# A change to a kernel

A Trainium2 kernel in Tile for eight cores. Each change is traced through the code before it is run; then its result is given, and at the end why.

## The inputs

From the reference program:

~~~python
kernel_name = 'mk_audio_tower_d1_tok_audfeat768_r4_c40f69'
~~~

The reference program's inputs, by name, type and shape, before any split over the cores:

~~~text
x: bfloat16 [64, 256, 192]
L0_tok_Wq: bfloat16 [8, 16]
L0_tok_bq: bfloat16 [8]
L0_tok_Wkv: bfloat16 [16, 16]
L0_tok_bkv: bfloat16 [8]
L0_attn_Wq: bfloat16 [192, 768]
L0_attn_Wk: bfloat16 [192, 192]
L0_attn_Wv: bfloat16 [192, 192]
L0_attn_Wo: bfloat16 [768, 192]
L0_ffn_in_weight: bfloat16 [768, 192]
L0_ffn_in_bias: bfloat16 [768]
L0_ffn_out_weight: bfloat16 [768, 192]
~~~

## The kernel

This version passes the check below.

~~~python
import numpy as np
import ml_dtypes
from concourse import mybir
import concourse.bass as bass
BF = mybir.dt.bfloat16
F32 = mybir.dt.float32
A = mybir.AluOpType
AF = mybir.ActivationFunctionType
X = mybir.AxisListType.X
N_LOC, D, T, HID = 8, 192, 128, 768
NH, NKV, HD = 12, 3, 64
ATTN_SCALE = float((HD * 4 / 12) ** (-0.5))
TOK_SCALE = float(1.0 / np.sqrt(np.float32(D)))
GN = 4
def input_shard_spec():
    return {"x": (("core_a", "core_b", "hbm"), None, None)}
def _tables():
    p = np.arange(128)
    ident = np.eye(128, dtype=np.float32)
    same = (p[:, None] // 8) == (p[None, :] // 8)
    mask = np.where(same, 0.0, -1e30).astype(np.float32)
    bd = ((p[:, None] // 16) == np.arange(8)[None, :]).astype(np.float32)
    inv = 1.0 / (10000.0 ** (np.arange(0, HD, 2, dtype=np.float32) / HD))
    fr = np.outer(np.arange(T, dtype=np.float32), inv.astype(np.float32)).astype(np.float32)
    cos, sin = np.cos(fr), np.sin(fr)
    ck = np.concatenate([cos, cos], 1)
    sk = np.concatenate([sin, -sin], 1)
    cq = np.concatenate([ck, ck], 1).T
    sq = np.concatenate([-sk, -sk], 1).T
    sel = np.zeros((128, 24), np.float32)
    sel[:24] = np.eye(24)
    oh = (p[:, None] % 8 == np.arange(8)[None, :]).astype(np.float32)
    ones = np.ones((128, 1), np.float32)
    parts = [sel, bd, oh, ones, ident, mask, cq, sq, ck, sk]
    offs, o = [], 0
    for a in parts:
        offs.append((o, o + a.shape[1]))
        o += a.shape[1]
    return np.concatenate(parts, 1).astype(ml_dtypes.bfloat16), offs, offs[5][1]
def kernel(tc, ins, outs):
    nc = tc.nc
    V, S, P, PE = nc.vector, nc.scalar, nc.gpsimd, nc.tensor
    x, out = ins["x"], outs[0]
    tab, offs, split = _tables()
    cst = nc.inline_tensor(tab, name="cst_tab")
    from contextlib import ExitStack
    with ExitStack() as es:
        cp = es.enter_context(tc.sbuf_pool(name="const", bufs=1))
        wk = es.enter_context(tc.sbuf_pool(name="work", bufs=2))
        ps = es.enter_context(tc.psum_pool(name="ps", bufs=4))
        pbig = es.enter_context(tc.psum_pool(name="pbig", bufs=2))
        def bank(shape, dt=F32):
            return ps.tile(shape, dt, name="mm", tag="mm")
        wsmall = cp.tile([24, 16], BF, name="wsmall")
        nc.sync.dma_start(out=wsmall[0:8, :], in_=ins["L0_tok_Wq"][:, :])
        nc.scalar.dma_start(out=wsmall[8:24, :], in_=ins["L0_tok_Wkv"][:, :])
        ct = cp.tile([128, split], BF, name="ct")
        nc.sync.dma_start(out=ct[:], in_=cst[:, 0:split])
        xs = cp.tile([128, N_LOC, 2, D], BF, name="xs")
        def load_x(a, b):
            nc.sync.dma_start(out=xs[:, a:b], in_=x[a:b].rearrange("n (h p) d -> p n h d", h=2))
        b_b = cp.tile([128, 2, 8], BF, name="b_b")
        nc.scalar.dma_start(out=b_b[:, 0], in_=ins["L0_tok_bq"][None, :].broadcast_to([128, 8]))
        nc.scalar.dma_start(out=b_b[:, 1], in_=ins["L0_tok_bkv"][None, :].broadcast_to([128, 8]))
        load_x(0, 1)
        load_x(1, 2)
        load_x(2, 4)
        wq = cp.tile([96, 2, HID], BF, name="wq")
        nc.scalar.dma_start(out=wq[:], in_=ins["L0_attn_Wq"][:, :].rearrange("(c p) f -> p c f", c=2))
        wkv = cp.tile([96, 2, 384], BF, name="wkv")
        nc.scalar.dma_start(out=wkv[:, :, 0:192], in_=ins["L0_attn_Wk"][:, :].rearrange("(c p) f -> p c f", c=2))
        nc.scalar.dma_start(out=wkv[:, :, 192:384], in_=ins["L0_attn_Wv"][:, :].rearrange("(c p) f -> p c f", c=2))
        ct2 = cp.tile([128, tab.shape[1] - split], BF, name="ct2")
        nc.scalar.dma_start(out=ct2[:], in_=cst[:, split:])
        load_x(4, 8)
        wo = cp.tile([128, 6, D], BF, name="wo")
        nc.scalar.dma_start(out=wo[:], in_=ins["L0_attn_Wo"][:, :].rearrange("(p c) f -> p c f", p=128))
        win = cp.tile([128, 6, D], BF, name="win")
        nc.scalar.dma_start(out=win[:], in_=ins["L0_ffn_in_weight"][:, :].rearrange("(p c) f -> p c f", p=128))
        wout = cp.tile([128, 6, D], BF, name="wout")
        nc.scalar.dma_start(out=wout[:], in_=ins["L0_ffn_out_weight"][:, :].rearrange("(p c) f -> p c f", p=128))
        binr = cp.tile([128, 6], BF, name="binr")
        nc.scalar.dma_start(out=binr[:], in_=ins["L0_ffn_in_bias"][:].rearrange("(p c) -> p c", p=128))
        sel, bd, oh, ones, ident, mask = [ct[:, a:b] for a, b in offs[:6]]
        cq, sq, ck, sk = [ct2[:, a - split:b - split] for a, b in offs[6:]]
        eps = cp.tile([128, 1], F32, name="eps")
        V.memset(eps[:], 1e-5)
        S.preload_act_table_set("natural_log_exp_and_others")
        bw_ps = bank([128, 24])
        wrep = cp.tile([24, 8, 16], BF, name="wrep")
        V.tensor_copy(wrep[:], wsmall[:, :][:, None, :].broadcast_to([24, 8, 16]))
        PE.matmul(bw_ps[:], lhsT=wrep[:].rearrange("p b t -> p (b t)"), rhs=sel[0:24, :], start=True, stop=True)
        bdqk = cp.tile([128, 2, 64], BF, name="bdqk")
        bdv = cp.tile([128, 64], BF, name="bdv")
        bdm = bd[:, :, None].broadcast_to([128, 8, 8])
        for j, (dst, sc) in enumerate(((bdqk[:, 0], TOK_SCALE), (bdqk[:, 1], 1.0), (bdv[:], 1.0))):
            V.scalar_tensor_tensor(dst.rearrange("p (b s) -> p b s", s=8),
                                   bw_ps[:, j * 8:(j + 1) * 8][:, None, :].broadcast_to([128, 8, 8]),
                                   sc, bdm, A.mult, A.mult)
        bqs = cp.tile([128, 8, 8], F32, name="bqs")
        V.tensor_scalar(bqs[:], b_b[:, 0][:, None, :].broadcast_to([128, 8, 8]), TOK_SCALE, None, A.mult)
        bcf = cp.tile([128, 2], F32, name="bcf")
        bsel = cp.tile([128, 2, 8], F32, name="bsel")
        V.tensor_tensor(bsel[:], b_b[:], oh[:, None, :].broadcast_to([128, 2, 8]), A.mult)
        V.tensor_reduce(bcf[:], bsel[:], X, A.add)
        V.tensor_scalar(bcf[:, 0:1], bcf[:, 0:1], TOK_SCALE, None, A.mult)
        h_all = cp.tile([128, N_LOC, D], BF, name="h_all")
        h2 = cp.tile([128, N_LOC, D], BF, name="h2")
        rcp = cp.tile([128, N_LOC, NH], F32, name="rcp")
        t1 = cp.tile([128, 6, N_LOC, T], BF, name="t1")
        t2 = cp.tile([128, 6, N_LOC, T], BF, name="t2")
        kT = cp.tile([128, N_LOC, 2, NKV, T], BF, name="kT")
        va = cp.tile([128, N_LOC, NKV, 65], BF, name="va")
        V.memset(va[:, :, :, 64:65], 1.0)
        z2T = cp.tile([97, 2, N_LOC, T], BF, name="z2T")
        o_sb = cp.tile([128, N_LOC, D], BF, name="o_sb")
        every = cp.tile([128, 8, N_LOC, D], BF, name="every")
        winT = cp.tile([97, 2, HID], BF, name="winT")
        mhalf = cp.tile([128, 1], F32, name="mhalf")
        P.memset(mhalf[:], -0.5)
        def ln_stats(src):
            st = wk.tile([128, 6], F32, name="st", bufs=4)
            mv = wk.tile([128, 2], F32, name="mv", bufs=6)
            V.bn_stats(st[:], src)
            V.bn_aggr(mv[:], st[:])
            return mv
        def ln_transpose(z, dst, rows=96):
            tp = bank([96, 2, T], BF)
            for c in range(2):
                PE.transpose(tp[:, c], z[:, c * 96:(c + 1) * 96], ident)
            V.tensor_copy(dst, tp[:])
        ctx = [dict() for _ in range(N_LOC)]
        def a1(n):
            c_ = ctx[n]
            qk = bank([96, 2, 2, 128])
            for hf in range(2):
                for c in range(2):
                    PE.matmul(qk[:, c, hf], lhsT=xs[:, n, hf, c * 96:(c + 1) * 96],
                              rhs=bdqk[:].rearrange("p a b -> p (a b)"), start=True, stop=True)
            qT = wk.tile([96, 2, 128], BF, name="qT", bufs=4)
            kTt = wk.tile([96, 2, 128], BF, name="kTt", bufs=4)
            qk4 = qk[:].rearrange("p c h f -> p (c h) f")
            V.tensor_tensor(qT[:].rearrange("p c (h f) -> p (c h) f", h=2), qk4[:, :, 0:64],
                            bqs[0:96].rearrange("p b s -> p (b s)")[:, None, :].broadcast_to([96, 4, 64]), A.add)
            S.copy(kTt[:].rearrange("p c (h f) -> p (c h) f", h=2), qk4[:, :, 64:128])
            qv = bank([128, 2, D])
            for hf in range(2):
                for w, wgt in enumerate((bdqk[:, 0], bdv[:])):
                    PE.matmul(qv[hf * 64:(hf + 1) * 64, w], lhsT=wgt, rhs=xs[:, n, hf], start=True, stop=True)
            q = wk.tile([128, D], BF, name="q", bufs=5)
            v = wk.tile([128, D + 1], BF, name="v", bufs=5)
            S.activation(q[:], qv[:, 0], AF.Identity, bias=bcf[:, 0:1])
            S.activation(v[:, 0:D], qv[:, 1], AF.Identity, bias=bcf[:, 1:2])
            P.memset(v[:, D:D + 1], 1.0)
            c_.update(qT=qT, kTt=kTt, q=q, v=v)
        def a2(n):
            c_ = ctx[n]
            L = bank([128, T])
            PE.matmul(L[:], lhsT=ident, rhs=mask, start=True, stop=False)
            for c in range(2):
                PE.matmul(L[:], lhsT=c_["qT"][:, c], rhs=c_["kTt"][:, c], start=False, stop=c == 1)
            nm = wk.tile([128, 1], BF, name="nm", bufs=4)
            V.tensor_reduce(nm[:], L[:], X, A.max, negate=True)
            c_.update(nm=nm)
        def a3(n):
            c_ = ctx[n]
            LT = bank([128, T])
            PE.matmul(LT[:], lhsT=ident, rhs=mask, start=True, stop=False)
            for c in range(2):
                PE.matmul(LT[:], lhsT=c_["kTt"][:, c], rhs=c_["qT"][:, c], start=False, stop=False)
            PE.matmul(LT[:], lhsT=c_["nm"][:].broadcast_to([128, 128]), rhs=ident, start=False, stop=True)
            pT = wk.tile([128, T], BF, name="pT", bufs=4)
            S.activation(pT[:], LT[:], AF.Exp)
            c_.update(pT=pT)
        def a4(n):
            c_ = ctx[n]
            av = bank([128, D + 1])
            rc = wk.tile([128, 1], F32, name="rc", bufs=4)
            PE.matmul(av[:], lhsT=c_["pT"][:], rhs=c_["v"][:], start=True, stop=True)
            V.reciprocal(rc[:], av[:, D:D + 1])
            V.scalar_tensor_tensor(h_all[:, n], av[:, 0:D], rc[:], c_["q"][:], A.mult, A.add)
            mv = ln_stats(h_all[:, n])
            rs = wk.tile([128, 1], F32, name="rs", bufs=4)
            S.activation(rs[:], mv[:, 1:2], AF.Ln, bias=eps[:])
            S.activation(rs[:], rs[:], AF.Exp, scale=-0.5)
            z = wk.tile([128, D], BF, name="z", bufs=4)
            P.tensor_scalar(z[:], h_all[:, n], mv[:, 0:1], rs[:], A.subtract, A.mult)
            c_.update(z=z)
        def a5(n):
            c_ = ctx[n]
            zT = wk.tile([96, 2, T], BF, name="zT", bufs=4)
            ln_transpose(c_["z"], zT[:])
            c_.update(zT=zT)
        def b1(n):
            c_ = ctx[n]
            zT = c_["zT"]
            kv = bank([128, 384])
            for c in range(2):
                PE.matmul(kv[:], lhsT=zT[:, c], rhs=wkv[:, c], start=c == 0, stop=c == 1)
            kb = wk.tile([128, NKV, HD], BF, name="kb", bufs=3)
            S.copy(kb[:], kv[:, 0:192].rearrange("p (g d) -> p g d", g=NKV))
            S.copy(va[:, n, :, 0:64], kv[:, 192:384].rearrange("p (g d) -> p g d", g=NKV))
            qp = pbig.tile([128, 6, T], F32, name="qp", tag="sc")
            for c in range(6):
                for cc in range(2):
                    PE.matmul(qp[:, c], lhsT=wq[:, cc, c * 128:(c + 1) * 128], rhs=zT[:, cc], start=cc == 0, stop=cc == 1)
            qb = wk.tile([128, 6, T], BF, name="qb", bufs=3)
            S.copy(qb[:], qp[:])
            k1 = wk.tile([128, NKV, HD], BF, name="k1", bufs=3)
            k2 = wk.tile([128, NKV, HD], BF, name="k2", bufs=3)
            kr = wk.tile([128, NKV, 160], BF, name="kr", bufs=3)
            P.tensor_tensor(k1[:], kb[:], ck[:, None, :].broadcast_to([128, NKV, HD]), A.mult)
            for a in range(2):
                b = 1 - a
                P.tensor_tensor(k2[:, :, a * 32:(a + 1) * 32], kb[:, :, b * 32:(b + 1) * 32],
                                sk[:, None, a * 32:(a + 1) * 32].broadcast_to([128, NKV, 32]), A.mult)
            V.tensor_tensor(kr[:, :, 0:128].rearrange("p m (c d) -> p m c d", c=2),
                            k1[:, :, None, :].broadcast_to([128, NKV, 2, HD]),
                            k2[:, :, None, :].broadcast_to([128, NKV, 2, HD]), A.add)
            V.tensor_tensor(kr[:, :, 128:160], k1[:, :, 0:32], k2[:, :, 0:32], A.add)
            V.tensor_tensor(t1[:, :, n], qb[:], cq[:, None, :].broadcast_to([128, 6, T]), A.mult)
            (P if n % 2 else V).tensor_tensor(t2[:, :, n], qb[:], sq[:, None, :].broadcast_to([128, 6, T]), A.mult)
            c_.update(kr=kr)
        def b2(n):
            kr = ctx[n]["kr"]
            kp = bank([128, 2, NKV, T], BF)
            for w in range(2):
                for kvh in range(NKV):
                    PE.transpose(kp[:, w, kvh], kr[:, kvh, w * 32:w * 32 + 128], ident)
            V.tensor_copy(kT[:, n], kp[:])
        tts = (t1, t2)
        def exp_scores(dst, src):
            S.activation(dst, src, AF.Exp, scale=ATTN_SCALE)
        def score_mm(dst, n, kvh, w, last):
            for par in range(2):
                r = slice(par * 64, par * 64 + 64)
                PE.matmul(dst[:, par], lhsT=kT[r, n, w, kvh],
                          rhs=tts[w][r, 2 * kvh:2 * kvh + 2, n], start=w == 0, stop=last)
        def fast_scores(pe_t, units):
            sp = pbig.tile([128, 2, len(units), 2 * T], F32, name="sc", tag="sc")
            for u, (n, kvh) in enumerate(units):
                for w in range(2):
                    score_mm(sp[:, :, u], n, kvh, w, w == 1)
            exp_scores(pe_t[:].rearrange("p a u j k -> p a u (j k)"), sp[:])
        def safe_scores(pe_t, units):
            for u, (n, kvh) in enumerate(units):
                nmh = wk.tile([128, 2, 2], BF, name="nmh")
                mp = pbig.tile([128, 2, 512], F32, name="sc_m", tag="sc")
                for j in range(2):
                    for w in range(2):
                        for par in range(2):
                            r = slice(par * 64, par * 64 + 64)
                            PE.matmul(mp[:, par, j * T:(j + 1) * T], lhsT=tts[w][r, 2 * kvh + j, n],
                                      rhs=kT[r, n, w, kvh], start=w == 0, stop=w == 1)
                V.tensor_reduce(nmh[:], mp[:, :, 0:2 * T].rearrange("p a (j k) -> p a j k", j=2), X, A.max, negate=True)
                sp = pbig.tile([128, 2, 512], F32, name="sc_s", tag="sc")
                for w in range(2):
                    score_mm(sp[:, :, 0:2 * T], n, kvh, w, False)
                for par in range(2):
                    for j in range(2):
                        PE.matmul(sp[:, par, j * T:(j + 1) * T],
                                  lhsT=nmh[:, par, j:j + 1].broadcast_to([128, 128]), rhs=ident,
                                  start=False, stop=j == 1)
                exp_scores(pe_t[:, :, u].rearrange("p a j k -> p a (j k)"), sp[:, :, 0:2 * T])
        UNITS = [(n, kvh) for n in range(N_LOC) for kvh in range(NKV)]
        def c1(tiles, scores, keep):
            for a in tiles:
                pe_t = wk.tile([128, 2, 2, 2, T], BF, name="pe_t", bufs=5)
                scores(pe_t, UNITS[2 * a:2 * a + 2])
                keep[a] = pe_t
        def c2(n, pts):
            osb = wk.tile([128, NH, HD], BF, name="osb", bufs=3)
            for hh in range(2):
                op = bank([128, 6, 65])
                for k in range(6):
                    h = hh * 6 + k
                    kvh, j, par = h // 4, (h % 4) // 2, h % 2
                    u = n * NKV + kvh
                    PE.matmul(op[:, k], lhsT=pts[u // 2][:, par, u % 2, j], rhs=va[:, n, kvh], start=True, stop=True)
                hs = slice(hh * 6, hh * 6 + 6)
                V.reciprocal(rcp[:, n, hs], op[:, :, 64])
                V.tensor_tensor(osb[:, hs], op[:, :, 0:64], rcp[:, n, hs][:, :, None].broadcast_to([128, 6, 64]), A.mult)
            ctx[n].update(osb=osb)
        def c3(n):
            otp = bank([128, 6, T], BF)
            of = ctx[n]["osb"][:].rearrange("p a d -> p (a d)").rearrange("p (m c) -> p c m", c=6)
            for c in range(6):
                PE.transpose(otp[:, c], of[:, c], ident)
            ot = wk.tile([128, 6, T], BF, name="ot", bufs=3)
            S.copy(ot[:], otp[:])
            ctx[n].update(ot=ot)
        def c4(n):
            ot = ctx[n]["ot"]
            wp = bank([128, D])
            for c in range(6):
                PE.matmul(wp[:], lhsT=ot[:, c], rhs=wo[:, c], start=c == 0, stop=c == 5)
            V.tensor_tensor(h2[:, n], h_all[:, n], wp[:], A.add)
            mv = ln_stats(h2[:, n])
            rs = wk.tile([128, 1], F32, name="rs2", bufs=4)
            P.tensor_scalar(rs[:], mv[:, 1:2], 1e-5, None, A.add)
            P.tensor_tensor(rs[:], rs[:], mhalf[:], A.pow)
            z = wk.tile([128, D], BF, name="z2", bufs=4)
            P.tensor_scalar(z[:], h2[:, n], mv[:, 0:1], rs[:], A.subtract, A.mult)
            ctx[n].update(z2=z)
        def c5(n):
            ln_transpose(ctx[n]["z2"], z2T[0:96, :, n])
        def safe_attention(ns):
            keep = {}
            c1(sorted({(n * NKV + k) // 2 for n in ns for k in range(NKV)}), safe_scores, keep)
            for n in ns:
                c2(n, keep)
                c3(n)
                c4(n)
                c5(n)
        def out_of_range(g):
            r = rcp[:, g * GN:(g + 1) * GN].rearrange("p n h -> p (n h)")
            ext = wk.tile([128, 2], F32, name="ext")
            bad = wk.tile([128, 1], BF, name="bad")
            V.tensor_reduce(ext[:, 0:1], r, X, A.max)
            V.tensor_reduce(ext[:, 1:2], r, X, A.min)
            V.tensor_scalar(ext[:, 1:2], ext[:, 1:2], 1e-30, None, A.is_lt)
            V.scalar_tensor_tensor(bad[:], ext[:, 0:1], 1e20, ext[:, 1:2], A.is_gt, A.max)
            bp = bank([128, 1])
            PE.matmul(bp[:], lhsT=bad[:].broadcast_to([128, 128]), rhs=ones, start=True, stop=True)
            fl = cp.tile([1, 1], mybir.dt.int32, name=f"fl{g}")
            V.tensor_copy(fl[:], bp[0:1, :])
            return nc.values_load(fl[0:1, 0:1], min_val=0, max_val=128)
        def ffn_prep():
            for half in range(2):
                tp = bank([96, 6, 128], BF)
                for c in range(6):
                    PE.transpose(tp[:, c], win[:, c, half * 96:(half + 1) * 96], ident)
                V.tensor_copy(winT[0:96, half], tp[:].rearrange("p c f -> p (c f)"))
            bp = bank([6, 128], BF)
            PE.transpose(bp[:], binr[:], ident)
            brow = cp.tile([6, 128], BF, name="brow")
            V.tensor_copy(brow[:], bp[:])
            nc.sync.dma_start(out=winT[96:97, 0].rearrange("p (c f) -> p c f", c=6), in_=brow[:])
            P.memset(winT[96:97, 1], 0.0)
            P.memset(z2T[96:97], 1.0)
        def f1(n0):
            ns = slice(n0, n0 + 2)
            hs = wk.tile([128, 6, 2, T], BF, name="hs", bufs=2)
            for c0, cn in ((0, 4), (4, 2)):
                hp = pbig.tile([128, cn, 2 * T], F32, name="hp", tag="sc")
                for k in range(cn):
                    c = c0 + k
                    for cc in range(2):
                        PE.matmul(hp[:, k], lhsT=winT[:, cc, c * 128:(c + 1) * 128], rhs=z2T[:, cc, ns],
                                  start=cc == 0, stop=cc == 1)
                S.activation(hs[:, c0:c0 + cn].rearrange("p c n t -> p c (n t)"), hp[:], AF.Gelu)
            ctx[n0].update(hs=hs)
        def f2(n0):
            hs = ctx[n0]["hs"]
            for i in range(2):
                n = n0 + i
                fp = bank([128, D])
                for c in range(6):
                    PE.matmul(fp[:], lhsT=hs[:, c, i], rhs=wout[:, c], start=c == 0, stop=c == 5)
                V.tensor_tensor(o_sb[:, n], h2[:, n], fp[:], A.add)
        def send(n0, n1):
            with tc.collective(replica_groups=[list(range(8))], shared_outs=[every[:, :, n0:n1]], sems=1) as cc:
                (recv,) = cc.sems
                cc.remote_dma_broadcast_einops(every[:, :, n0:n1], o_sb[:, n0:n1], remote_sem=recv,
                                               repeat="R p n f -> S p R n f")
                cc.wait_inc(recv, 16, acquire=[every[:, :, n0:n1]])
            ov = out[:, :, :].rearrange("(r n) p f -> p r n f", r=8)
            for r in range(8):
                nc.sync.dma_start(out=ov[:, r, n0:n1], in_=every[:, r, n0:n1])
        def run(stages, ticks, offset=0):
            for t in ticks:
                for lag, fn in stages:
                    n = t - lag
                    if 0 <= n < N_LOC:
                        fn(n)
        engines = {mybir.EngineType.PE}
        pts, flags = {}, {}
        def sc(n):
            c1(([n // 2 * 3, n // 2 * 3 + 1] if n % 2 == 0 else [n // 2 * 3 + 2]), fast_scores, pts)
        def avn(n):
            c2(n, pts)
            if n % GN == GN - 1:
                flags[n // GN] = out_of_range(n // GN)
        stages = [(4, c5), (3, c4), (2, c3), (1, avn), (0, sc)]
        with tc.manual_schedule(engines=engines):
            run([(6, b2), (5, b1), (4, a5), (3, a4), (2, a3), (1, a2), (0, a1)], range(N_LOC + 6))
            ffn_prep()
            run(stages, range(N_LOC + 4))
        for g in range(2):
            with tc.If(flags[g] != 0):
                safe_attention(range(g * GN, g * GN + GN))
            f1(4 * g)
            f2(4 * g)
            send(4 * g, 4 * g + 2)
            f1(4 * g + 2)
            f2(4 * g + 2)
            send(4 * g + 2, 4 * g + 4)
~~~

## The check

Each version is built for the chip and then run in the instruction-level simulator with its race detector on. The run must end, and the outputs must be finite and agree with the reference within bounds. A version can fail by a data race, a semaphore race, a deadlock, NaN or inf, wrong values, a read of memory that it has not written, or a refusal by the build. The simulator fills memory that was never written with NaN and refuses most reads of bytes that still belong to an earlier tile. Tile gives a tile its slot at its first write; tiles of one tag take their slots in the order in which the code first writes them, while other ready work may be reordered; a deadlock over slots is found when the kernel is built. The race detector takes semaphore waits and drains, with what follows from them, as order. Queue order serves between TensorE's matmuls and transposes, except in the row-tile case below; on another engine it does not order a compute instruction's write after an earlier compute instruction's read, whatever the distance. It also counts as data races, when nothing orders them, two engines on one PSUM bank and 32-partition quadrant, reads included; two matmuls from different row tiles of one tiling mode into one bank and quadrant; and two Pool instructions in which different Q7 cores both read or both write the same 16 partitions, the cores being counted from each operand's start partition. A wait on an engine's compute instruction covers its earlier compute instructions. Most reads of SBUF or PSUM bytes last written under another tensor's name are refused, padding included.

## Change 1, to the kernel above

~~~diff
--- before.py
+++ after.py
@@ -106,7 +106,7 @@
         V.tensor_scalar(bcf[:, 0:1], bcf[:, 0:1], TOK_SCALE, None, A.mult)
         h_all = cp.tile([128, N_LOC, D], BF, name="h_all")
         h2 = cp.tile([128, N_LOC, D], BF, name="h2")
-        rcp = cp.tile([128, N_LOC, NH], F32, name="rcp")
+        rcp = cp.tile([128, N_LOC, NH + 1], F32, name="rcp")
         t1 = cp.tile([128, 6, N_LOC, T], BF, name="t1")
         t2 = cp.tile([128, 6, N_LOC, T], BF, name="t2")
         kT = cp.tile([128, N_LOC, 2, NKV, T], BF, name="kT")
@@ -153,32 +153,31 @@
             S.activation(v[:, 0:D], qv[:, 1], AF.Identity, bias=bcf[:, 1:2])
             P.memset(v[:, D:D + 1], 1.0)
             c_.update(qT=qT, kTt=kTt, q=q, v=v)
-        def a2(n):
-            c_ = ctx[n]
-            L = bank([128, T])
-            PE.matmul(L[:], lhsT=ident, rhs=mask, start=True, stop=False)
-            for c in range(2):
-                PE.matmul(L[:], lhsT=c_["qT"][:, c], rhs=c_["kTt"][:, c], start=False, stop=c == 1)
-            nm = wk.tile([128, 1], BF, name="nm", bufs=4)
-            V.tensor_reduce(nm[:], L[:], X, A.max, negate=True)
-            c_.update(nm=nm)
-        def a3(n):
-            c_ = ctx[n]
+        def a2(n, safe=False):
+            c_ = ctx[n]
+            nm = None
+            if safe:
+                L = bank([128, T])
+                PE.matmul(L[:], lhsT=ident, rhs=mask, start=True, stop=False)
+                for c in range(2):
+                    PE.matmul(L[:], lhsT=c_["qT"][:, c], rhs=c_["kTt"][:, c], start=False, stop=c == 1)
+                nm = wk.tile([128, 1], BF, name="nm", bufs=2)
+                V.tensor_reduce(nm[:], L[:], X, A.max, negate=True)
             LT = bank([128, T])
             PE.matmul(LT[:], lhsT=ident, rhs=mask, start=True, stop=False)
             for c in range(2):
-                PE.matmul(LT[:], lhsT=c_["kTt"][:, c], rhs=c_["qT"][:, c], start=False, stop=False)
-            PE.matmul(LT[:], lhsT=c_["nm"][:].broadcast_to([128, 128]), rhs=ident, start=False, stop=True)
+                PE.matmul(LT[:], lhsT=c_["kTt"][:, c], rhs=c_["qT"][:, c], start=False, stop=not safe and c == 1)
+            if safe:
+                PE.matmul(LT[:], lhsT=nm[:].broadcast_to([128, 128]), rhs=ident, start=False, stop=True)
             pT = wk.tile([128, T], BF, name="pT", bufs=4)
             S.activation(pT[:], LT[:], AF.Exp)
             c_.update(pT=pT)
         def a4(n):
             c_ = ctx[n]
             av = bank([128, D + 1])
-            rc = wk.tile([128, 1], F32, name="rc", bufs=4)
             PE.matmul(av[:], lhsT=c_["pT"][:], rhs=c_["v"][:], start=True, stop=True)
-            V.reciprocal(rc[:], av[:, D:D + 1])
-            V.scalar_tensor_tensor(h_all[:, n], av[:, 0:D], rc[:], c_["q"][:], A.mult, A.add)
+            V.reciprocal(rcp[:, n, NH:NH + 1], av[:, D:D + 1])
+            V.scalar_tensor_tensor(h_all[:, n], av[:, 0:D], rcp[:, n, NH:NH + 1], c_["q"][:], A.mult, A.add)
             mv = ln_stats(h_all[:, n])
             rs = wk.tile([128, 1], F32, name="rs", bufs=4)
             S.activation(rs[:], mv[:, 1:2], AF.Ln, bias=eps[:])
@@ -262,21 +261,22 @@
                                   lhsT=nmh[:, par, j:j + 1].broadcast_to([128, 128]), rhs=ident,
                                   start=False, stop=j == 1)
                 exp_scores(pe_t[:, :, u].rearrange("p a j k -> p a (j k)"), sp[:, :, 0:2 * T])
-        UNITS = [(n, kvh) for n in range(N_LOC) for kvh in range(NKV)]
-        def c1(tiles, scores, keep):
-            for a in tiles:
-                pe_t = wk.tile([128, 2, 2, 2, T], BF, name="pe_t", bufs=5)
-                scores(pe_t, UNITS[2 * a:2 * a + 2])
-                keep[a] = pe_t
-        def c2(n, pts):
+        def c1(n, scores):
+            pts = []
+            for kvs in ((0, 1), (2,)):
+                pe_t = wk.tile([128, 2, len(kvs), 2, T], BF, name=f"pe_t{len(kvs)}", bufs=3)
+                scores(pe_t, [(n, kvh) for kvh in kvs])
+                pts.append(pe_t)
+            ctx[n].update(pts=pts)
+        def c2(n):
+            pts = ctx[n]["pts"]
             osb = wk.tile([128, NH, HD], BF, name="osb", bufs=3)
             for hh in range(2):
                 op = bank([128, 6, 65])
                 for k in range(6):
                     h = hh * 6 + k
                     kvh, j, par = h // 4, (h % 4) // 2, h % 2
-                    u = n * NKV + kvh
-                    PE.matmul(op[:, k], lhsT=pts[u // 2][:, par, u % 2, j], rhs=va[:, n, kvh], start=True, stop=True)
+                    PE.matmul(op[:, k], lhsT=pts[kvh // 2][:, par, kvh % 2, j], rhs=va[:, n, kvh], start=True, stop=True)
                 hs = slice(hh * 6, hh * 6 + 6)
                 V.reciprocal(rcp[:, n, hs], op[:, :, 64])
                 V.tensor_tensor(osb[:, hs], op[:, :, 0:64], rcp[:, n, hs][:, :, None].broadcast_to([128, 6, 64]), A.mult)
@@ -304,16 +304,8 @@
             ctx[n].update(z2=z)
         def c5(n):
             ln_transpose(ctx[n]["z2"], z2T[0:96, :, n])
-        def safe_attention(ns):
-            keep = {}
-            c1(sorted({(n * NKV + k) // 2 for n in ns for k in range(NKV)}), safe_scores, keep)
-            for n in ns:
-                c2(n, keep)
-                c3(n)
-                c4(n)
-                c5(n)
-        def out_of_range(g):
-            r = rcp[:, g * GN:(g + 1) * GN].rearrange("p n h -> p (n h)")
+        def out_of_range():
+            r = rcp[:].rearrange("p n h -> p (n h)")
             ext = wk.tile([128, 2], F32, name="ext")
             bad = wk.tile([128, 1], BF, name="bad")
             V.tensor_reduce(ext[:, 0:1], r, X, A.max)
@@ -322,7 +314,7 @@
             V.scalar_tensor_tensor(bad[:], ext[:, 0:1], 1e20, ext[:, 1:2], A.is_gt, A.max)
             bp = bank([128, 1])
             PE.matmul(bp[:], lhsT=bad[:].broadcast_to([128, 128]), rhs=ones, start=True, stop=True)
-            fl = cp.tile([1, 1], mybir.dt.int32, name=f"fl{g}")
+            fl = cp.tile([1, 1], mybir.dt.int32, name="fl")
             V.tensor_copy(fl[:], bp[0:1, :])
             return nc.values_load(fl[0:1, 0:1], min_val=0, max_val=128)
         def ffn_prep():
@@ -367,31 +359,34 @@
             ov = out[:, :, :].rearrange("(r n) p f -> p r n f", r=8)
             for r in range(8):
                 nc.sync.dma_start(out=ov[:, r, n0:n1], in_=every[:, r, n0:n1])
-        def run(stages, ticks, offset=0):
-            for t in ticks:
-                for lag, fn in stages:
-                    n = t - lag
-                    if 0 <= n < N_LOC:
-                        fn(n)
-        engines = {mybir.EngineType.PE}
-        pts, flags = {}, {}
-        def sc(n):
-            c1(([n // 2 * 3, n // 2 * 3 + 1] if n % 2 == 0 else [n // 2 * 3 + 2]), fast_scores, pts)
-        def avn(n):
-            c2(n, pts)
-            if n % GN == GN - 1:
-                flags[n // GN] = out_of_range(n // GN)
-        stages = [(4, c5), (3, c4), (2, c3), (1, avn), (0, sc)]
-        with tc.manual_schedule(engines=engines):
-            run([(6, b2), (5, b1), (4, a5), (3, a4), (2, a3), (1, a2), (0, a1)], range(N_LOC + 6))
-            ffn_prep()
-            run(stages, range(N_LOC + 4))
-        for g in range(2):
-            with tc.If(flags[g] != 0):
-                safe_attention(range(g * GN, g * GN + GN))
-            f1(4 * g)
-            f2(4 * g)
-            send(4 * g, 4 * g + 2)
-            f1(4 * g + 2)
-            f2(4 * g + 2)
-            send(4 * g + 2, 4 * g + 4)
+        def front(n, safe):
+            a1(n)
+            a2(n, safe)
+            a4(n)
+            a5(n)
+            b1(n)
+            b2(n)
+        def back(n, safe):
+            c1(n, safe_scores if safe else fast_scores)
+            c2(n)
+            c3(n)
+            c4(n)
+            c5(n)
+        for n in range(N_LOC):
+            front(n, False)
+            if n == 0:
+                ffn_prep()
+            back(n, False)
+        flag = out_of_range()
+        for n0 in range(0, N_LOC, 2):
+            f1(n0)
+            f2(n0)
+        with tc.If(flag != 0):
+            for n in range(N_LOC):
+                front(n, True)
+                back(n, True)
+            for n0 in range(0, N_LOC, 2):
+                f1(n0)
+                f2(n0)
+        send(0, 4)
+        send(4, 8)
~~~

### Trace

1. The hunks, in order.
- `rcp` grows to `[128, N_LOC, NH + 1]` fp32; column 12 is new.
- `a2` and `a3` merge into `a2(n, safe)`; the maximum pass (`L`, `nm`, now `bufs=2`) runs only when safe; the `stop` flag on `LT` moves. Tag "mm".
- `a4` drops `rc` and uses `rcp[:, n, NH:NH + 1]`.
- `c1` makes two tiles per `n`, tags `pe_t2` and `pe_t1`, `bufs=3`; `c2` indexes `pts[kvh // 2]`; `sp` of tag "sc" takes `len(units)` 2 or 1.
- `safe_attention` goes; `out_of_range` reads all of `rcp`; one flag `fl`.
- `manual_schedule` and the staged loop go; `front` and `back` run per `n`; `ffn_prep` follows `front(0)`; the unconditional `f1`/`f2` all precede one `If`, whose body calls them again; the sends become `send(0, 4)` and `send(4, 8)`.

2. Is `rcp` fully written before `out_of_range` reads it? `a4` writes column 12 for each `n`. `c2` writes `hs` = 0:6 and 6:12. The loop covers n = 0..7 before `flag = out_of_range()`, so all 8 × 13 columns are written. The `[128, 1]` fp32 slice is a legal pointer scalar on VectorE, and Tile tracks the read after `V.reciprocal`.

3. Is the `LT` group whole? Fast: the mask matmul with `start=True`, then c = 0 with stop False and c = 1 with stop True. Safe: the `nm` matmul closes it. Each path has one start and one stop in one bank.

4. Can `S.activation(pT[:], LT[:], AF.Exp)` overflow without the maximum? Masked entries hold -1e30 and give 0. The others are sums over D = 192 of q·k, with q scaled by `TOK_SCALE`; fp32 exp overflows near 88. The input values are not printed, so the size of the scores cannot be formed. For q and k of order one before scaling, scores are of order one to a few. An overflow stays possible but is not shown by the printed lines.

5. `c2` indices: h = 0 gives kvh 0, `pts[0][:, 0, 0, 0]`; h = 5 gives kvh 1, j 0, par 1, `pts[0][:, 1, 1, 0]`; h = 11 gives kvh 2, j 1, par 1, `pts[1][:, 1, 0, 1]`. `pts[1]` has unit extent 1 and index 0 fits. The heads meet the right tiles.

6. The banks of `sp` in `fast_scores`: `sp = pbig.tile([128, 2, len(units), 2 * T], F32, ...)`. With two units a partition holds 2 × 2 × 256 × 4 = 4096 bytes; par 0 covers bytes 0–2047 and par 1 bytes 2048–4095, one bank each. Before the change every call had two units (`UNITS[2 * a:2 * a + 2]`, 24 units). With `kvs = (2,)` the shape is `[128, 2, 1, 256]`, 2048 bytes: par 0 at bytes 0–1023, par 1 at 1024–2047. The slot is 4096 bytes, the largest tile of tag "sc", but the strides follow the tile's shape, so both halves lie in one bank.

7. Who writes those halves? `score_mm` loops `for par in range(2)` with `r = slice(par * 64, par * 64 + 64)` and issues `PE.matmul(dst[:, par], lhsT=kT[r, n, w, kvh], rhs=tts[w][r, ...], start=w == 0, stop=last)`. The operands start at partition 0 and at partition 64, each 64 rows, so these are two row tiles of one tiling mode. Both outputs span 128 partitions, all four quadrants. For n = 0, kvh = 2 the order is: (w0, par0, start), (w0, par1, start), (w1, par0), (w1, par1).

8. Does anything order par 0 against par 1? The columns are disjoint, so no data dependency joins them, and both sit on the TensorE queue with queue order only. The check does not accept queue order across row tiles, and it counts two such matmuls into one bank and quadrant as a data race. The Trainium skill, "PSUM — Partial Sum Buffer", states that different row tiles cannot use one bank at once, that software must keep them apart, and that such writes raise the collision error. No line puts a wait between the two. The race arises at the second matmul of the group, in `back(0, False)`, on every schedule, and again for each n up to 7.

9. The same layout also spoils the values. The same page states that a first matmul clears the written-bits of the whole bank on the quadrants it writes. The (w0, par1) start clears the bits of par 0, so (w1, par0) overwrites rather than adds, and heads 8 and 10 lose the w = 0 term. In the two-unit tile, unit 1 starts in each bank only after unit 0 has finished both w, so those sums survive. On a chip the wrong values would show at the output.

10. `safe_scores` with one unit: `mp` and `sp` keep the fixed shape `[128, 2, 512]`, so each par has its own bank. The destination `pe_t[:, :, 0]` is `[128, 2, 256]` and matches `sp[:, :, 0:2 * T]`.

11. Slots without the staged order: each "mm" tile is written and read within its own function, and each "sc" tile (`qp`, `sp`, `sp`, later `hp`) is consumed before the next but one is written. `pe_t2` and `pe_t1` are read in `c2` of the same n. `q` and `v` end at `a4`, `zT` at `b1`, `kr` at `b2`. Every release depends only on work written earlier, so no cycle forms. Inside the `If`, `a1` makes fresh tiles, and no work tile from outside is read. PSUM remains 4 + 2 × 2 = 8 banks.

12. SBUF: `pe_t` goes from 5 × 2048 = 10240 bytes to 3 × 2048 + 3 × 1024 = 9216; `rcp` gains 32 bytes; `rc` goes. The total shrinks.

13. `ffn_prep` moved earlier: it writes `winT` and row 96 of `z2T`; `c5` writes rows 0:96. `f1` reads all 97 rows after both. `o_sb[:, 0:8]` is written by `f2` before the sends, and rewritten in the `If` before them.

14. The sends: `every[:, :, 0:4]` receives `o_sb[:, 0:4]`, each collective has its own `recv`, and `cc.wait_inc(recv, 16, acquire=...)` precedes the eight stores. The two ranges cover n = 0..7. How the builder counts increments for a larger transfer is not printed.

15. Weighing. The row-tile conflict in the one-unit `sp` is certain, sits on the unconditional path at n = 0, and comes first. On a chip the lost w = 0 term is certain too, but it comes later. An overflow in `a2` depends on unseen inputs and is merely possible. The forecast is a data race on one PSUM bank between the par 0 and par 1 matmuls of `score_mm`.

Verdict before the run: it fails with a data race (chance of passing: 3 in 100).

### Result

The version failed with a data race.

~~~text
concourse.bass_interp.WorkerRaceCondition: Worker process crashed during simulation: 1 (exit code 1), 2 (exit code 1), 3 (exit code 1), 4 (exit code 1), 5 (exit code 1), 6 (exit code 1), 7 (exit code 1), 8 (exit code 1)
Worker 1 raised bass_rust.PsumBankConflict: PSUM bank conflict (core 0): PE WRITE(sc_284) and the earlier PE WRITE(sc_284) both use PSUM bank 4, partitions 0-31, and nothing orders them: the earlier instruction is PE instruction #102 and engine PE is only synchronized with PE instructions through #70. PSUM collision: two Tensor Engine matmuls from different row tiles (stationary operands at SBUF partitions 0 and 64, tiling mode 64x128) write the same PSUM bank quadrant (partitions 0-127 and 0-127) without ordering. The PE array runs different row tiles of one tiling mode concurrently; on trn2  [cut]
Prior Instruction I-285 :  PE Matmult out=[dt.float32@sc_284_set:[[512, 128], [1, 256]]] in=[dt.bfloat16@t1_156_set+4096:[[6144, 64], [1024, 2], [1, 128]], dt.bfloat16@kT_158_set+256:[[6144, 64], [1, 128]]] start_tensor_calc=True stop_tensor_calc=False tile_size=(64, 128) tile_position=(0, 0) ldweights=False  layer=timed_kernel
Current Instruction I-286 :  PE Matmult out=[dt.float32@sc_284_set+256:[[512, 128], [1, 256]]] in=[dt.bfloat16@t1_156_set+397312:[[6144, 64], [1024, 2], [1, 128]], dt.bfloat16@kT_158_set+393472:[[6144, 64], [1, 128]]] start_tensor_calc=True stop_tensor_calc=False tile_size=(64, 128) tile_position=(64, 0) ldweights=False  layer=timed_kernel
Prior Instruction Traceback:
File "kernel.py", line 379, in kernel
back(n, False)
File "kernel.py", line 370, in back
c1(n, safe_scores if safe else fast_scores)
File "kernel.py", line 268, in c1
scores(pe_t, [(n, kvh) for kvh in kvs])
~~~

## Trying a fix

Steps 6 to 8 found this fault. I-285 and I-286 are the w = 0 matmuls for par 0 and 1, from SBUF partitions 0 and 64; `sc_284_set` and `sc_284_set+256` share bank 4. Each par needs its own bank, which also removes step 9's clearing.

~~~diff
--- before.py
+++ after.py
@@ -237,9 +237,9 @@
                           rhs=tts[w][r, 2 * kvh:2 * kvh + 2, n], start=w == 0, stop=last)
         def fast_scores(pe_t, units):
-            sp = pbig.tile([128, 2, len(units), 2 * T], F32, name="sc", tag="sc")
+            sp = pbig.tile([128, 2, 2, 2 * T], F32, name="sc", tag="sc")
             for u, (n, kvh) in enumerate(units):
                 for w in range(2):
                     score_mm(sp[:, :, u], n, kvh, w, w == 1)
-            exp_scores(pe_t[:].rearrange("p a u j k -> p a u (j k)"), sp[:])
+            exp_scores(pe_t[:].rearrange("p a u j k -> p a u (j k)"), sp[:, :, 0:len(units)])
         def safe_scores(pe_t, units):
             for u, (n, kvh) in enumerate(units):
~~~

The par stride becomes 2048 bytes for one unit too, so the two row tiles write separate banks and par 1's start cannot clear par 0's bits. The slot stays 4096 bytes and PSUM stays at 8 banks. The sliced `sp` matches `pe_t` and skips unwritten columns. What remains is step 4's unshifted exponential, the larger sends of step 14, and TensorE order now left to the scheduler; none shows a definite fault, so a pass is likelier. Chance of passing: 77 in 100.

The patched version passed the check.

The pass confirms that the two `par` halves no longer meet in one bank; the patched version was not run on a chip. The patch cures the fault by layout, with no added wait, and keeps the per-`n` split of `c1`. It gives up the smaller one-unit tile, whose second-unit columns now stay unused, but the slot of tag "sc" is no larger. `safe_scores` already has fixed 512-column halves. No run tested step 9's lost term alone.

## Why change 1 failed

The Trainium skill, "PSUM — Partial Sum Buffer", gives the rule: different row tiles must not write one bank at the same time, and software must keep them apart. Before the change every call of `fast_scores` had two units, so the `par` stride was a whole bank. On a chip such writes raise error 1004 at four or more columns, by that page (not run here).

The trace in hindsight. Steps 6 to 8 decided it, and the run bears them out: it stopped at the second matmul of the first one-unit group, in `back(n, False)`.

Step 4 rested on unprinted inputs and guessed scores of order one; the patched version keeps the same `a2`, so any overflow there did not fail the check. Step 14 left the increment count open; `repeat=` is a push whose count does not follow the size of the transfer, and the larger sends passed with the declared 16. The lost w = 0 term of step 9 was never seen in an output, because the race stopped the run first.

To carry over. When a change makes an inner dimension of a PSUM tile variable, recompute the byte stride between the slices written by different row tiles for every size it takes. Slices that matmuls of different row tiles of one tiling mode (here with operands at partitions 0 and 64) write on the same 32-partition quadrants, with no wait or explicit drain between them, must still fall in different 2 KiB banks.
